# A change to a kernel

A Trainium2 kernel in raw Bass. Each change is traced through the code before it is run; then its result is given, and at the end why.

## The inputs

The reference program's inputs, by name, type and shape:

~~~text
L0_attn_x: float32 [16, 256, 128]
L0_attn_Wq: float32 [128, 128]
L0_attn_Wk: float32 [128, 128]
L0_attn_Wv: float32 [128, 128]
L0_attn_Wbeta: float32 [128, 4]
L0_attn_Wo: float32 [128, 128]
L0_attn_g_norm: float32 [32]
L0_ffn_W_r: float32 [128, 128]
L0_ffn_W_k: float32 [128, 128]
L0_ffn_W_v: float32 [128, 128]
L0_ffn_mu_r: float32 [128]
L0_ffn_mu_k: float32 [128]
L1_attn_Wq: float32 [8, 16, 128, 64]
L1_attn_bq: float32 [8, 16, 64]
L1_attn_Wk: float32 [8, 16, 128, 64]
L1_attn_bk: float32 [8, 16, 64]
L1_attn_Wv: float32 [8, 16, 128, 64]
L1_attn_bv: float32 [8, 16, 64]
L1_attn_Wo: float32 [8, 1024, 128]
L1_attn_bo: float32 [8, 128]
L1_attn_ln1_s: float32 [8, 128]
L1_attn_ln1_b: float32 [8, 128]
L1_attn_W1: float32 [8, 128, 512]
L1_attn_b1: float32 [8, 512]
L1_attn_W2: float32 [8, 512, 128]
L1_attn_b2: float32 [8, 128]
L1_attn_ln2_s: float32 [8, 128]
L1_attn_ln2_b: float32 [8, 128]
L1_ffn_weight: float32 [128, 128]
L1_ffn_ln_gamma: float32 [128]
L1_ffn_ln_beta: float32 [128]
L2_attn_Wq: float32 [128, 128]
L2_attn_bq: float32 [128]
L2_attn_Wk: float32 [128, 128]
L2_attn_bk: float32 [128]
L2_attn_Wv: float32 [128, 128]
L2_attn_bv: float32 [128]
L2_ffn_wi_w: float32 [512, 128]
L2_ffn_wo_w: float32 [128, 512]
L2_ffn_lora_As: float32 [8, 16, 128]
L2_ffn_lora_Bs: float32 [8, 512, 16]
L2_ffn_top_k_indices: int32 [2]
L2_ffn_top_k_values: float32 [2]
L3_attn_Wq: float32 [128, 128]
L3_attn_bq: float32 [128]
L3_attn_Wk: float32 [128, 128]
L3_attn_bk: float32 [128]
L3_attn_Wv: float32 [128, 128]
L3_attn_bv: float32 [128]
L3_attn_Wpos: float32 [128, 128]
L3_attn_Wout: float32 [128, 128]
L3_attn_bout: float32 [128]
L3_attn_u_bias: float32 [16, 8]
L3_attn_v_bias: float32 [16, 8]
L3_attn_ln_gamma: float32 [128]
L3_attn_ln_beta: float32 [128]
L3_ffn_w_gate: float32 [352, 128]
L3_ffn_w_up: float32 [352, 128]
L3_ffn_w_down: float32 [128, 352]
~~~

## The kernel

This version passes the check below. Parts that the changes do not touch are left out, as marked.

~~~python
import math
from contextlib import ExitStack
import concourse.bass as bass
import numpy as np
from concourse import mybir
F32 = mybir.dt.float32
I32 = mybir.dt.int32
ALU = mybir.AluOpType
ACT = mybir.ActivationFunctionType
AX = mybir.AxisListType
P = 128
B, T, D = 16, 256, 128
QT = 4
GT = QT * P
G = B * T // GT
NQ = GT // T
TQ = T // P
C_IDENT = 0
C_ONES = C_IDENT + P
C_UPPER = C_ONES + P
C_UPPER_EQ = C_UPPER + P
C_LEVEL = C_UPPER_EQ + P
LEVELS = 7
C_ROPE = C_LEVEL + LEVELS * P
C_COS = C_ROPE + T
C_SIN = C_COS + T
C_KEYS = C_SIN + T
C_EXPERT = C_KEYS + T
C_BLOCK = C_EXPERT + 1
C_NEGHALF = C_BLOCK + P
C_TINY = C_NEGHALF + 32
C_ALL = C_TINY + 1
ARENA = 25728
# ... lines 34 to 59 left out
class Ev:
    def __init__(self, ctx, nc, name, per=1, credit=0):
        self.sem, self.per, self.credit = ctx.enter_context(nc.semaphore(name)), per, credit
    def wait(self, eng, t, k=None):
        eng.wait_ge(self.sem, t * self.per + ((self.per if k is None else k) + self.credit))
    def wait_free(self, eng, t, k=None):
        eng.wait_ge(self.sem, t * self.per + (self.per if k is None else k))
    def grant(self, eng):
        eng.sem_inc(self.sem, self.credit)
def over_groups(eng, parts, gate=None, opening=None):
    most = max(lag for lag, _ in parts)
    first = most + most % 2
    def slot(s):
        if s == most and gate:
            gate()
        for lag, fn in parts:
            if 0 <= s - lag < G:
                fn(s - lag, (s - lag) % 2)
    if opening:
        opening()
    for s in range(first):
        slot(s)
    if most == first and gate:
        gate()
    with eng.Fori(0, (G - first) // 2) as j:
        if opening:
            opening()
        for v in range(2):
            for lag, fn in parts:
                fn(2 * j + (first + v - lag), (first + v - lag) % 2)
    for s in range(G, G + most):
        slot(s)
def over_layers(eng, layers, parts_of, hooks, opening=lambda: None):
    def slot(parts, s, low, high):
        for lag, fn in parts:
            if low <= s - lag < high:
                fn(s - lag, (s - lag) % 2)
    def one_layer(layer, low):
        parts = parts_of(layer)
        opening()
        for s in range(2):
            hooks[s](layer)
            slot(parts, s, low, G)
        hooks[2](layer)
        with eng.Fori(0, (G - 2) // 2) as j:
            opening()
            for v in range(2):
                for lag, fn in parts:
                    fn(2 * j + (2 + v - lag), (v - lag) % 2)
    one_layer(0, 0)
    with eng.Fori(1, layers) as layer:
        one_layer(layer, -G)
    parts = parts_of(layers - 1)
    opening()
    for s in range(G, G + 2):
        slot(parts, s, 0, G)
STAGES = ("ffn0", "attn0", "ffn0", "ffn1", "attn1", "ffn1", "ffn2", "attn2", "ffn2", "ffn3", "attn3", "ffn3")
def macaron(nc, A, out, stages=STAGES):
    ctx = ExitStack()
    with ctx:
        def sb(name, shape, dt=F32):
            return ctx.enter_context(nc.sbuf_tensor(name, shape, dt))
        def sem(name):
            return ctx.enter_context(nc.semaphore(name))
        grants = []
        def ev(name, per=1, credit=0, by=None):
            e = Ev(ctx, nc, name, per, credit)
            if credit:
                grants.append((by, e))
            return e
# ... lines 130 to 132 left out
            def scratch(name, shape):
                size = math.prod(shape[1:])
                at = taken.get(stage, 0)
                taken[stage] = at + size
                assert taken[stage] <= ARENA, (stage, name, taken[stage])
                a = arena[0:shape[0], at:at + size]
                if len(shape) > 2:
                    dims = "abcd"[:len(shape) - 1]
                    a = a.rearrange(f"p ({' '.join(dims)}) -> p {' '.join(dims)}", **dict(zip(dims, shape[1:])))
                return a
            return scratch
        bank = ctx.enter_context(nc.psum_tensor("bank", [P, 8, 512], F32))
# ... lines 145 to 154 left out
        def tiles(g):
            return x[:, bass.ds(g * QT, QT), :]
        def tile(g, q):
            return x[:, bass.ds(g * QT + q, 1), :].rearrange("p a d -> p (a d)")
# ... lines 159 to 171 left out
        xt_ready = ev("xt_ready", credit=2, by="scalar")
        def apart(eng):
            eng.sem_inc(passed[eng.engine], 1)
        def second_ln(n, eps, rep, apply_scale=None):
# ... lines 176 to 208 left out
            def t(g):
                return g + n * G
# ... lines 211 to 338 left out
        if "ffn1" in used:
# ... lines 340 to 359 left out
            LIMIT = float(np.float32(128.0) - np.float32(1e-5))
            MAGIC = 1.5 * 2.0 ** 23
# ... lines 362 to 548 left out
        BLOCK = 16
# ... lines 550 to 566 left out
        if "ffn3" in used:
            scratch = stage_memory("ffn3")
            NBH = QT * FF3 // BLOCK
# ... lines 570 to 752 left out
        def attn2(n, rep):
            stats_dve, rstd_pool, apply_dve, transpose_pe, copy_act = ln_steps(n, 1e-5)
            SC = 0.125
# ... lines 756 to 831 left out
            def exp_act(g, u):
                s = g + rep * G
                for b in range(NQ):
                    a2_negd.wait(nc.scalar, s, b + 1)
                    for i in range(TQ):
                        q = b * TQ + i
                        last = nc.scalar.activation(a2_p[:, q, :], bank[:, 5 + b, i * T:(i + 1) * T], ACT.Exp,
                                                    bias=a2_neg[:, q:q + 1], scale=SC,
                                                    accum_out=a2_sum[:, q:q + 1])
                    last.then_inc(a2_pr.sem, 1)
# ... lines 842 to 984 left out
                def fn(g, u):
                    s = g + rep * G
                    a0_tcopied.wait(nc.tensor, s)
                    if b:
                        a0_o_c.wait(nc.tensor, s, b)
                    for c in range(TQ):
                        at = slice((b * TQ + c) * P, (b * TQ + c + 1) * P)
                        for i in range(2):
                            last = nc.tensor.matmul(bank[:, 3 - i + 3 * c, :].rearrange("p (h t) -> p h t", h=H0),
                                                    a0_T[:, 1, at], a0_Z[:, i, :, at], start=True, stop=True)
                        last.then_inc(a0_gram.sem, 1)
                    for k in range(LEVELS):
                        for c in range(TQ):
                            j = (b * LEVELS + k) * TQ + c
                            if k:
                                a0_next.wait(nc.tensor, s, j - TQ + 1)
                            else:
                                a0_masked.wait(nc.tensor, s, b * TQ + c + 1)
                            for h in range(H0):
                                last = nc.tensor.matmul(bank[:, 2 + 3 * c, h * P:(h + 1) * P], a0_A[:, c, h, :],
                                                        a0_I[:, c, h, :] if k else ident, start=True, stop=True)
                            last.then_inc(a0_ax.sem, 1)
                        for c in range(TQ):
                            j = (b * LEVELS + k) * TQ + c
                            a0_axm.wait(nc.tensor, s, j + 1)
                            for h in range(H0):
                                if k < LEVELS - 1:
                                    nc.tensor.matmul(bank[:, 3 + 3 * c, h * P:(h + 1) * P],
                                                     a0_It[:, c, h, :] if k else ident, a0_X[:, c, h, :],
                                                     start=True, stop=True)
                                last = nc.tensor.matmul(bank[:, 4 + 3 * c, h * P:(h + 1) * P], a0_X[:, c, h, :],
                                                        a0_It[:, c, h, :] if k else ident, start=True, stop=True)
                            last.then_inc(a0_xax.sem, 1)
                    a0_next.wait(nc.tensor, s, (b + 1) * LEVELS * TQ)
                    q0, q1 = b * TQ, b * TQ + 1
                    for h in range(H0):
                        last = nc.tensor.matmul(bank[:, 2, h * DK0:(h + 1) * DK0], a0_It[:, 0, h, :],
                                                a0_vb[:, u, q0, st(h)], start=True, stop=True)
                    last.then_inc(a0_err_p.sem, 1)
                    a0_err_c.wait(nc.tensor, s, TQ * b + 1)
                    nc.tensor.matmul(bank[:, 3, 0:D], a0_qk[:, u, q0, D:2 * D], a0_err[:, 0, :],
                                     start=True, stop=True).then_inc(a0_S_p.sem, 1)
                    a0_S_c.wait(nc.tensor, s, b + 1)
                    nc.tensor.matmul(bank[:, 4, 0:D], a0_T[:, 2, q1 * P:(q1 + 1) * P], a0_S[:],
                                     start=True, stop=True).then_inc(a0_P_p.sem, 1)
                    a0_r_c.wait(nc.tensor, s, b + 1)
                    for h in range(H0):
                        last = nc.tensor.matmul(bank[:, 2, h * DK0:(h + 1) * DK0], a0_It[:, 1, h, :],
                                                a0_r[:, st(h)], start=True, stop=True)
                    last.then_inc(a0_err_p.sem, 1)
                    for h in range(H0):
                        nc.tensor.matmul(bank[:, 5, h * DK0:(h + 1) * DK0], a0_QK[:, 0, h, :], a0_err[:, 0, st(h)],
                                         start=True, stop=True)
                    a0_err_c.wait(nc.tensor, s, TQ * b + 2)
                    nc.tensor.matmul(bank[:, 5, D:2 * D], a0_T[:, 0, q1 * P:(q1 + 1) * P], a0_S[:],
                                     start=True, stop=False)
                    for h in range(H0):
                        last = nc.tensor.matmul(bank[:, 5, D + h * DK0:D + (h + 1) * DK0], a0_QK[:, 1, h, :],
                                                a0_err[:, 1, st(h)], start=False, stop=(h == H0 - 1))
                    last.then_inc(a0_o_p.sem, 1)
# ... lines 1045 to 1057 left out
                def fn(g, u):
                    s = g + rep * G
                    four = lambda a: a.rearrange("p (h t) -> p h t", h=H0)
                    for c in range(TQ):
                        a0_gram.wait(nc.vector, s, b * TQ + c + 1)
                        nc.vector.tensor_tensor(a0_A[:, c, :, :], four(bank[:, 2 + 3 * c, :]), mask(C_UPPER), ALU.mult)
                        nc.vector.tensor_tensor(a0_QK[:, c, :, :], four(bank[:, 3 + 3 * c, :]), mask(C_UPPER_EQ),
                                                ALU.mult).then_inc(a0_masked.sem, 1)
                    for k in range(LEVELS):
                        for c in range(TQ):
                            j = (b * LEVELS + k) * TQ + c
                            a0_ax.wait(nc.vector, s, j + 1)
                            nc.vector.tensor_tensor(a0_X[:, c, :, :], four(bank[:, 2 + 3 * c, :]),
                                                    mask(C_LEVEL + k * P), ALU.mult).then_inc(a0_axm.sem, 1)
                        for c in range(TQ):
                            j = (b * LEVELS + k) * TQ + c
                            a0_xax.wait(nc.vector, s, j + 1)
                            for i, (dst, on) in enumerate(((a0_I, k < LEVELS - 1), (a0_It, True))):
                                if on:
                                    old = dst[:, c, :, :] if k else mask(C_IDENT)
                                    last = nc.vector.tensor_tensor(dst[:, c, :, :], old,
                                                                   four(bank[:, 3 + i + 3 * c, :]), ALU.subtract)
                            last.then_inc(a0_next.sem, 1)
                    a0_err_p.wait(nc.vector, s, TQ * b + 1)
                    nc.vector.tensor_copy(a0_err[:, 0, :], bank[:, 2, 0:D]).then_inc(a0_err_c.sem, 1)
                    a0_S_p.wait(nc.vector, s, b + 1)
                    nc.vector.tensor_tensor(a0_S[:], bank[:, 3, 0:D], table[:, C_BLOCK:C_BLOCK + P], ALU.mult)\
                        .then_inc(a0_S_c.sem, 1)
                    a0_P_p.wait(nc.vector, s, b + 1)
                    nc.vector.tensor_tensor(a0_r[:], a0_vb[:, u, b * TQ + 1, :], bank[:, 4, 0:D], ALU.subtract)\
                        .then_inc(a0_r_c.sem, 1)
                    a0_err_p.wait(nc.vector, s, TQ * b + 2)
                    nc.vector.tensor_copy(a0_err[:, 1, :], bank[:, 2, 0:D]).then_inc(a0_err_c.sem, 1)
                    a0_o_p.wait(nc.vector, s, b + 1)
                    nc.vector.tensor_copy(a0_o[:, b * TQ:(b + 1) * TQ, :],
                                          bank[:, 5, 0:TQ * D].rearrange("p (q d) -> p q d", q=TQ))\
                        .then_inc(a0_o_c.sem, 1)
# ... lines 1095 to 1125 left out
            def program_pool(e):
                if n:
                    x_written.wait(e, n * G - 1)
                nc.gpsimd.memset(a0_Z[:], 0.0).then_inc(a0_zeroed, 1)
                over_groups(e, [(0, rstd_pool), (2, unit_pool), (3, out_pool)])
# ... lines 1131 to 1141 left out
        NL1, HK1, F1 = 8, 1024, 512
        NB1, NF1 = HK1 // P, F1 // P
        if "attn1" in used:
# ... lines 1145 to 1161 left out
            bv1 = sb("bv1", [P, NB1])
            b11 = sb("b11", [P, NF1])
            bd1 = sb("bd1", [P, 6])
# ... lines 1165 to 1175 left out
            a1_h = scratch("a1_h", [P, NF1, GT])
            a1_g2 = scratch("a1_g2", [P, GT])
            a1_r = scratch("a1_r", [P, 2, GT])
            a1_x1 = scratch("a1_x1", [P, GT])
            a1_st = scratch("a1_st", [P, 2, QT, 6])
            a1_mv = scratch("a1_mv", [P, 2, QT, 2])
            a1_rs = scratch("a1_rs", [P, 2, QT])
            a1_xn = scratch("a1_xn", [P, 2, QT, D])
            a1_fin = scratch("a1_fin", [P, 2, GT])
            a1_half0, a1_half1 = sem("a1_half0"), sem("a1_half1")
            a1_wo_loaded = sem("a1_wo_loaded")
            a1_mlp_loaded = sem("a1_mlp_loaded")
            a1_bias_qkv, a1_bias_y, a1_bias_mlp = sem("a1_bias_qkv"), sem("a1_bias_y"), sem("a1_bias_mlp")
            NP1 = 3 * NB1
            a1_proj = ev("a1_proj", per=NP1)
            a1_read = {"k": ev("a1_k_read", per=NB1, credit=NB1, by="scalar"),
# ... lines 1192 to 1200 left out
            a1_outd = ev("a1_outd", per=NB1, credit=4, by="tensor")
            a1_y_act = ev("a1_y_act", credit=1, by="scalar")
            a1_h_psum = ev("a1_h_psum", per=NF1)
            a1_h_act = ev("a1_h_act", per=NF1)
            a1_h2_psum = ev("a1_h2_psum", credit=1, by="tensor")
            a1_h2_act = ev("a1_h2_act", credit=2, by="scalar")
            a1_zt = ev("a1_zt", credit=G, by="scalar")
            a1_x1d = ev("a1_x1d")
            lns = []
            for i in (1, 2):
                lns.append({k: ev(f"a1_ln{i}_{k}", per=2 if k in ("stats", "rstd") else 1,
                                  credit=1 if k == "in" else 0, by="gpsimd") for k in
                            ("in", "turned", "stats", "rstd", "applied", "back")})
            a1_f_copied = ev("a1_f_copied", credit=2, by="gpsimd")
            a1_f_turned = ev("a1_f_turned", credit=2, by="tensor")
            RING1 = (2, 3, 4, 5, 7)
        def attn1(n, rep):
            stats_dve, rstd_pool, apply_dve, transpose_pe, _ = ln_steps(n, 1e-5)
            seqs = lambda a: [a[..., b * T:(b + 1) * T] for b in range(NQ)]
            def zT_of(g):
                if isinstance(g, int):
                    g = g % G
                return zT[:, bass.ds(g * GT, GT)]
            def first_act(g, u):
                xt_psum.wait(nc.scalar, g + n * G)
                apart(nc.scalar)
                nc.scalar.activation(zT_of(g), bank[:, u, :], ACT.Copy).then_inc(xt_ready.sem, 1)
            def weights_sync(sp):
                def one_layer(layer):
                    one = lambda k: A[f"L1_attn_{k}"][bass.ds(layer, 1)]
                    first = isinstance(layer, int)
                    H = HK1 // 2
                    for half, done in enumerate((a1_half0, a1_half1)):
                        if not first:
                            a1_proj.wait(sp, layer * G - 1, NP1 // 2 * (half + 1))
                        for k in "kqv":
                            src = one(f"W{k}").rearrange("l h d k -> d (l h) k")[:, 8 * half:8 * half + 8, :]
                            sp.dma_start(w1p[k][:, half * H:(half + 1) * H].rearrange("p (h k) -> p h k", h=8), src)\
                                .then_inc(done, 16)
                    if not first:
                        a1_outd.wait(sp, layer * G - 1)
                    sp.dma_start(wo1[:], one("Wo").rearrange("l (b p) d -> p (l b) d", p=P)).then_inc(a1_wo_loaded, 16)
                    if not first:
                        a1_h2_psum.wait(sp, layer * G - 1)
                    sp.dma_start(w1a[:], one("W1").rearrange("l d f -> d (l f)")).then_inc(a1_mlp_loaded, 16)
                    sp.dma_start(w1b[:], one("W2").rearrange("l (b p) d -> p (l b) d", p=P))\
                        .then_inc(a1_mlp_loaded, 16)
# ... lines 1248 to 1252 left out
            def steps(layer):
                def turn(g):
                    return layer * G + g
                def proj_pe(i):
                    def fn(g, u):
                        t = turn(g)
                        if i == 0:
                            a1_zt.wait_free(nc.tensor, t)
                        if i % 4 == 0 and isinstance(g, int):
                            nc.tensor.wait_ge((a1_half0, a1_half1)[i // 4], 48 * (layer + 1))
                        for j, k in enumerate("kqv"):
                            m = 3 * i + j
                            old = m - 5 if m >= 5 else m + NP1 - 4 if m < 4 else NP1 - 5
                            a1_read["kqv"[old % 3]].wait(nc.tensor, t if m >= 5 else t - 1, old // 3 + 1)
                            nc.tensor.matmul(bank[:, RING1[m % 5], :], w1p[k][:, i * P:(i + 1) * P], zT_of(g),
                                             start=True, stop=True).then_inc(a1_proj.sem, 1)
                    return fn
                def out_pe(i):
                    def fn(g, u):
                        t = turn(g)
                        a1_attd.wait(nc.tensor, t, i + 1)
                        if i == 0:
                            nc.tensor.wait_ge(a1_wo_loaded, 16 * (layer + 1))
                            a1_y_act.wait(nc.tensor, t - 1)
                            a1_h2_act.wait(nc.tensor, t - 2)
                        nc.tensor.matmul(bank[:, 6, :], wo1[:, i, :], a1_att[:, i % 4, :],
                                         start=(i == 0), stop=(i == NB1 - 1)).then_inc(a1_outd.sem, 1)
                    return fn
                def mlp_pe(g, u):
                    t = turn(g)
                    before = isinstance(g, int) and g < 0
                    nc.tensor.wait_ge(a1_mlp_loaded, 32 * (layer if before else layer + 1))
                    a1_x1d.wait(nc.tensor, t)
                    a1_zt.wait(nc.tensor, t - 1)
                    for i in range(NF1):
                        if i >= 2:
                            a1_h_act.wait(nc.tensor, t, i - 1)
                        nc.tensor.matmul(bank[:, i % 2, :], w1a[:, i * P:(i + 1) * P], a1_x1[:],
                                         start=True, stop=True).then_inc(a1_h_psum.sem, 1)
                    a1_y_act.wait(nc.tensor, t if isinstance(g, int) and g == G - 1 else t + 1)
                    for i in range(NF1):
                        a1_h_act.wait(nc.tensor, t, i + 1)
                        last = nc.tensor.matmul(bank[:, 6, :], w1b[:, i, :], a1_h[:, i, :],
                                                start=(i == 0), stop=(i == NF1 - 1))
                    last.then_inc(a1_h2_psum.sem, 1)
                def turn_in_pe(i):
                    def fn(g, u):
                        lns[i]["in"].wait(nc.tensor, turn(g))
                        for q in range(QT):
                            last = nc.tensor.transpose(bank[:, i, q * P:(q + 1) * P], a1_r[:, i, q * P:(q + 1) * P],
                                                       ident)
                        last.then_inc(lns[i]["turned"].sem, 1)
                    return fn
                def turn_back_pe(i):
                    def fn(g, u):
                        lns[i]["applied"].wait(nc.tensor, turn(g))
                        for q in range(QT):
                            last = nc.tensor.transpose(bank[:, i, q * P:(q + 1) * P], a1_xn[:, i, q, :], ident)
                        last.then_inc(lns[i]["back"].sem, 1)
                    return fn
                def exp_act(i):
                    def fn(g, u):
                        t = turn(g)
                        k, q = (bank[:, RING1[(3 * i + j) % 5], :] for j in range(2))
                        a1_proj.wait(nc.scalar, t, 3 * i + 1)
                        a1_read["v"].wait(nc.scalar, t, i - 1)
                        nc.scalar.activation(a1_ek[:, i % 2, :], k, ACT.Exp, bias=bqk[:, 0, i:i + 1])
                        nc.scalar.activation(a1_kf[:, i % 2, :], k, ACT.Relu, bias=bqk[:, 0, i:i + 1])\
                            .then_inc(a1_read["k"].sem, 1)
                        a1_proj.wait(nc.scalar, t, 3 * i + 2)
                        nc.scalar.activation(a1_eq[:, i % 2, :], q, ACT.Exp, bias=bqk[:, 1, i:i + 1])\
                            .then_inc(a1_qexp.sem, 1)
                    return fn
                def inv_act(i):
                    def fn(g, u):
                        t = turn(g)
                        a1_qfd.wait(nc.scalar, t, i + 1)
                        a1_attd.wait_free(nc.scalar, t, i + 1)
                        for q in range(NQ):
                            last = nc.scalar.activation(seqs(a1_z[:, i % 4, :])[q], seqs(a1_qf[:, i % 4, :])[q],
                                                        ACT.Ln, bias=table[:, C_TINY:C_TINY + 1],
                                                        scale=a1_ksum[:, i % 4, q:q + 1])
                        last.then_inc(a1_ln.sem, 1)
                        a1_ln.wait(nc.scalar, t, i + 1)
                        nc.scalar.activation(a1_z[:, i % 4, :], a1_z[:, i % 4, :], ACT.Exp, scale=-1.0)\
                            .then_inc(a1_inv.sem, 1)
                    return fn
                def gelu_table_act(g, u):
                    nc.scalar.preload_act_table_set("gelu_apprx_tanh_and_others")
                def y_act(g, u):
                    t = turn(g)
                    a1_outd.wait(nc.scalar, t)
                    lns[0]["in"].wait_free(nc.scalar, t)
                    nc.scalar.activation(a1_g[:], bank[:, 6, :], ACT.Gelu_apprx_tanh, bias=bd1[:, 0:1])\
                        .then_inc(a1_y_act.sem, 1)
                def h_act(g, u):
                    t = turn(g)
                    for i in range(NF1):
                        a1_h_psum.wait(nc.scalar, t, i + 1)
                        if i == 0:
                            a1_h2_psum.wait_free(nc.scalar, t)
                        nc.scalar.activation(a1_h[:, i, :], bank[:, i % 2, :], ACT.Gelu_apprx_tanh,
                                             bias=b11[:, i:i + 1]).then_inc(a1_h_act.sem, 1)
                    a1_h2_psum.wait(nc.scalar, t)
                    lns[1]["in"].wait_free(nc.scalar, t)
                    nc.scalar.activation(a1_g2[:], bank[:, 6, :], ACT.Gelu_apprx_tanh, bias=bd1[:, 3:4])\
                        .then_inc(a1_h2_act.sem, 1)
                def exp_table_act(g, u):
                    nc.scalar.preload_act_table_set("natural_log_exp_and_others")
                def back_act(i):
                    def fn(g, u):
                        t = turn(g)
                        lns[i]["back"].wait(nc.scalar, t)
                        if i == 0:
                            lns[1]["in"].wait_free(nc.scalar, t)
                            nc.scalar.activation(a1_x1[:], bank[:, 0, :], ACT.Identity, bias=bd1[:, 2:3],
                                                 scale=bd1[:, 1:2]).then_inc(a1_x1d.sem, 1)
                        else:
                            apart(nc.scalar)
                            nc.scalar.activation(zT_of(g), bank[:, 1, :], ACT.Identity, bias=bd1[:, 5:6],
                                                 scale=bd1[:, 4:5]).then_inc(a1_zt.sem, 1)
                    return fn
                def feature_dve(i):
                    def fn(g, u):
                        t = turn(g)
                        b = [bank[:, RING1[(3 * i + j) % 5], :] for j in range(3)]
                        a1_read["k"].wait(nc.vector, t, i + 1)
                        for q in range(NQ):
                            last = nc.vector.scalar_tensor_tensor(
                                seqs(a1_kf[:, i % 2, :])[q], seqs(a1_ek[:, i % 2, :])[q], 1.0,
                                seqs(a1_kf[:, i % 2, :])[q], ALU.min, ALU.add,
                                accum_out=a1_ksum[:, i % 4, q:q + 1])
                        last.then_inc(a1_kfd.sem, 1)
                        a1_qexp.wait(nc.vector, t, i + 1)
                        nc.vector.tensor_scalar(a1_eq[:, i % 2, :], a1_eq[:, i % 2, :], 1.0, -1.0, ALU.min, ALU.add)\
                            .then_inc(a1_qmin.sem, 1)
                        a1_qmin.wait(nc.vector, t, i + 1)
                        nc.vector.scalar_tensor_tensor(a1_qf[:, i % 4, :], b[1], bqk[:, 1, i:i + 1],
                                                       a1_eq[:, i % 2, :], ALU.add, ALU.max)\
                            .then_inc(a1_read["q"].sem, 1)
                        a1_proj.wait(nc.vector, t, 3 * i + 3)
                        a1_kfd.wait(nc.vector, t, i + 1)
                        for q in range(NQ):
                            last = nc.vector.scalar_tensor_tensor(
                                seqs(a1_kv_terms[:])[q], seqs(b[2])[q], bv1[:, i:i + 1],
                                seqs(a1_kf[:, i % 2, :])[q], ALU.add, ALU.mult,
                                accum_out=a1_kv[:, i % 4, q:q + 1])
                        last.then_inc(a1_read["v"].sem, 1)
                    return fn
                def att_dve(i):
                    def fn(g, u):
                        t = turn(g)
                        a1_read["v"].wait(nc.vector, t, i + 1)
                        a1_inv.wait(nc.vector, t, i + 1)
                        a1_outd.wait_free(nc.vector, t, i + 1)
                        for q in range(NQ):
                            last = nc.vector.scalar_tensor_tensor(
                                seqs(a1_att[:, i % 4, :])[q], seqs(a1_qf[:, i % 4, :])[q], a1_kv[:, i % 4, q:q + 1],
                                seqs(a1_z[:, i % 4, :])[q], ALU.mult, ALU.mult)
                        last.then_inc(a1_attd.sem, 1)
                    return fn
                def norm_stats_dve(i):
                    def fn(g, u):
                        t, e = turn(g), lns[i]
                        e["turned"].wait(nc.vector, t)
                        for q in range(QT):
                            last = nc.vector.bn_stats(a1_st[:, i, q, :], bank[:, i, q * P:(q + 1) * P])
                        last.then_inc(e["stats"].sem, 1)
                        e["stats"].wait(nc.vector, t, 1)
                        apart(nc.vector)
                        for q in range(QT):
                            last = nc.vector.bn_aggr(a1_mv[:, i, q, :], a1_st[:, i, q, :])
                        last.then_inc(e["stats"].sem, 1)
                    return fn
                def norm_dve(i):
                    def fn(g, u):
                        t, e = turn(g), lns[i]
                        e["rstd"].wait(nc.vector, t)
                        for q in range(QT):
                            last = nc.vector.tensor_scalar(a1_xn[:, i, q, :], bank[:, i, q * P:(q + 1) * P],
                                                           a1_mv[:, i, q, 0:1], a1_rs[:, i, q:q + 1],
                                                           ALU.subtract, ALU.mult)
                        last.then_inc(e["applied"].sem, 1)
                    return fn
                def query_pool(i):
                    def fn(g, u):
                        t = turn(g)
                        a = a1_qf[:, i % 4, :]
                        a1_read["q"].wait(nc.gpsimd, t, i + 1)
                        apart(nc.gpsimd)
                        nc.gpsimd.tensor_scalar(a, a, 1.0, 1.0, ALU.add, ALU.mult).then_inc(a1_qfd.sem, 1)
                    return fn
                def residual_pool(i):
                    def fn(g, u):
                        t = turn(g)
                        if i == 0:
                            a1_y_act.wait(nc.gpsimd, t)
                            nc.gpsimd.tensor_tensor(a1_r[:, 0, :], a1_g[:], zT_of(g), ALU.add)\
                                .then_inc(lns[0]["in"].sem, 1)
                        else:
                            a1_h2_act.wait(nc.gpsimd, t)
                            nc.gpsimd.tensor_tensor(a1_r[:, 1, :], a1_g2[:], a1_x1[:], ALU.add)\
                                .then_inc(lns[1]["in"].sem, 1)
                    return fn
                def norm_rstd_pool(i):
                    def fn(g, u):
                        t, e = turn(g), lns[i]
                        e["stats"].wait(nc.gpsimd, t)
                        apart(nc.gpsimd)
                        nc.gpsimd.tensor_scalar(a1_rs[:, i, :], a1_mv[:, i, :, 1], 1e-6, 1.0, ALU.add, ALU.mult)\
                            .then_inc(e["rstd"].sem, 1)
                        e["rstd"].wait(nc.gpsimd, t, 1)
                        nc.gpsimd.tensor_tensor(a1_rs[:, i, :], a1_rs[:, i, :], neghalf[:, 0:QT], ALU.pow)\
                            .then_inc(e["rstd"].sem, 1)
                    return fn
                pe, act, dve, pool = [], [], [], []
                def of(parts, fn, i):
                    parts.append((0, fn(i)) if i >= 0 else (1, fn(i + NB1)))
                for w in range(NB1):
# ... lines 1472 to 1476 left out
                    of(dve, att_dve, w - 2)
                    of(pool, query_pool, w - 1)
                    if w == 2:
                        pe.append((2, mlp_pe))
                        act += [(1, gelu_table_act), (1, y_act), (2, h_act), (1, exp_table_act)]
                        pool += [(1, residual_pool(0)), (2, residual_pool(1))]
                    if w == 3:
                        pe += [(1, turn_in_pe(0)), (2, turn_in_pe(1))]
                        dve += [(1, norm_stats_dve(0)), (2, norm_stats_dve(1))]
                    if w == 4:
                        pool += [(1, norm_rstd_pool(0)), (2, norm_rstd_pool(1))]
                    if w == 5:
                        dve += [(1, norm_dve(0)), (2, norm_dve(1))]
                    if w == 6:
                        pe += [(1, turn_back_pe(0)), (2, turn_back_pe(1))]
                        act += [(1, back_act(0)), (2, back_act(1))]
                return pe, act, dve, pool
            NO_HOOKS = [lambda layer: None] * 3
            def fin_pool(g, u):
                a1_f_turned.wait_free(nc.gpsimd, g)
                nc.gpsimd.tensor_copy(a1_fin[:, u, :], zT_of(g)).then_inc(a1_f_copied.sem, 1)
            def fin_pe(g, u):
                a1_f_copied.wait(nc.tensor, g)
                x_written.wait_free(nc.tensor, g + n * G)
                for q in range(QT):
                    last = nc.tensor.transpose(bank[:, 2 + u, q * P:(q + 1) * P], a1_fin[:, u, q * P:(q + 1) * P],
                                               ident)
                last.then_inc(a1_f_turned.sem, 1)
            def fin_dve(g, u):
                a1_f_turned.wait(nc.vector, g)
                nc.vector.tensor_tensor(tiles(g), bank[:, 2 + u, :].rearrange("p (q d) -> p q d", q=QT), tiles(g),
                                        ALU.add).then_inc(x_written.sem, 1)
# ... lines 1509 to 1515 left out
            def program_act(e):
                if n:
                    x_written.wait(e, n * G - 1)
                over_groups(e, [(0, first_act)])
                def bias(done):
                    def hook(layer):
                        e.wait_ge(done, layer + 1)
                        apart(e)
                    return hook
                over_layers(e, NL1, lambda layer: steps(layer)[1],
                            [bias(a1_bias_qkv), bias(a1_bias_y), bias(a1_bias_mlp)],
                            lambda: nc.scalar.preload_act_table_set("natural_log_exp_and_others"))
            def program_dve(e):
                over_groups(e, [(0, stats_dve), (1, apply_dve)])
                def per_d(first, layer):
                    return cols_d[:].rearrange("p (k l) -> p k l", l=NL1)[:, first:first + 3, bass.ds(layer, 1)]\
                        .rearrange("p k l -> p (k l)")
                def bias_qkv(layer):
                    if not isinstance(layer, int):
                        a1_qexp.wait(e, layer * G - 1)
                        a1_read["v"].wait(e, layer * G - 1)
                    nc.vector.tensor_copy(bqk[:], cols_qk[:].rearrange("p (j l b) -> p j l b", j=2, l=NL1)
                                          [:, :, bass.ds(layer, 1), :].rearrange("p j l b -> p j (l b)"))
                    nc.vector.tensor_copy(bv1[:], cols_v1[:, bass.ds(layer * NB1, NB1)]).then_inc(a1_bias_qkv, 1)
                    e.wait_ge(a1_bias_qkv, layer + 1)
                def bias_y(layer):
                    if not isinstance(layer, int):
                        a1_x1d.wait(e, layer * G - 1)
                    nc.vector.tensor_copy(bd1[:, 0:3], per_d(0, layer)).then_inc(a1_bias_y, 1)
                def bias_mlp(layer):
                    if not isinstance(layer, int):
                        a1_zt.wait(e, layer * G - 1)
                    nc.vector.tensor_copy(b11[:], cols_v1[:, bass.ds(NL1 * NB1 + layer * NF1, NF1)])
                    nc.vector.tensor_copy(bd1[:, 3:6], per_d(3, layer)).then_inc(a1_bias_mlp, 1)
                over_layers(e, NL1, lambda layer: steps(layer)[2], [bias_qkv, bias_y, bias_mlp])
                over_groups(e, [(0, fin_dve)])
            def program_pool(e):
                over_groups(e, [(0, rstd_pool)])
                xt_ready.wait(e, n * G + G - 1)
                over_layers(e, NL1, lambda layer: steps(layer)[3], NO_HOOKS)
                a1_zt.wait(e, NL1 * G - 1)
                over_groups(e, [(0, fin_pool)])
            programs["sync"].append(weights_sync)
# ... lines 1559 to 1563 left out
        if "attn3" in used:
# ... lines 1565 to 1634 left out
            def attn3_weights_dve(dve):
# ... lines 1636 to 1643 left out
                dve.wait_ge(a3_w, 4)
            def attn3_weights_pe(pe):
                pe.wait_ge(a3_w, 3)
                for j in range(3):
# ... lines 1648 to 1657 left out
        def attn3(n, rep):
# ... lines 1659 to 1661 left out
            SC = DH3 ** -0.5
# ... lines 1663 to 1788 left out
            def norm_dve(s, w):
                a3_exp.wait(nc.vector, s, w + 1)
                nc.vector.reciprocal(a3_inv[:, w % 4, :], a3_sum[:, w % 4, :]).then_inc(a3_invd.sem, 1)
                a3_invd.wait(nc.vector, s, w + 1)
                for i in range(TQ):
                    last = nc.vector.tensor_scalar(a3_p[:, w % 4, i, :], a3_p[:, w % 4, i, :],
                                                   a3_inv[:, w % 4, i:i + 1], None, ALU.mult)
                last.then_inc(a3_norm.sem, 1)
# ... lines 1797 to 1857 left out
            def program_dve(e):
                over_groups(e, [(0, stats_dve), (1, apply_dve), (1, stats2_dve), (2, apply2_dve),
                                (4, swap_dve), (4, proj_dve), (5, finish_dve), (4, main_dve)])
# ... lines 1861 to 1966 left out
_OUT = (B, T, D)
def kernel(**inputs):
# ... lines 1969 to 1972 left out
    for name, a in {**inputs, "table": host_table()}.items():
        a = np.ascontiguousarray(a)
        arrays[f"in_{name}_dram"] = a
        args[name] = nc.dram_tensor(f"in_{name}_dram", a.shape, mybir.dt.from_np(a.dtype), kind="ExternalInput").ap()
    out = nc.dram_tensor("out_dram", _OUT, F32, kind="ExternalOutput").ap()
# ... lines 1978 to 1981 left out
~~~

## The check

Each version is built for the chip and then run in the instruction-level simulator with its race detector on. The run must end, and the outputs must be finite and agree with the reference within bounds. A version can fail by a data race, a semaphore race, a deadlock, NaN or inf, wrong values, a read of memory that it has not written, or a refusal by the build. The simulator fills memory that was never written with NaN and refuses most reads of bytes that still belong to an earlier tile. The race detector takes semaphore waits and drains, with what follows from them, as order. Queue order serves between TensorE's matmuls and transposes, except in the row-tile case below; on another engine it does not order a compute instruction's write after an earlier compute instruction's read, whatever the distance. It also counts as data races, when nothing orders them, two engines on one PSUM bank and 32-partition quadrant, reads included; two matmuls from different row tiles of one tiling mode into one bank and quadrant; and two Pool instructions in which different Q7 cores both read or both write the same 16 partitions, the cores being counted from each operand's start partition. A wait on an engine's compute instruction covers its earlier compute instructions. Most reads of SBUF or PSUM bytes last written under another tensor's name are refused, padding included.

## Change 1, to the kernel above

~~~diff
--- before.py
+++ after.py
@@ -97,21 +97,20 @@
     def one_layer(layer, low):
         parts = parts_of(layer)
         opening()
-        for s in range(2):
+        for s in range(4):
             hooks[s](layer)
             slot(parts, s, low, G)
-        hooks[2](layer)
-        with eng.Fori(0, (G - 2) // 2) as j:
+        with eng.Fori(0, (G - 4) // 2) as j:
             opening()
             for v in range(2):
                 for lag, fn in parts:
-                    fn(2 * j + (2 + v - lag), (v - lag) % 2)
+                    fn(2 * j + (4 + v - lag), (v - lag) % 2)
     one_layer(0, 0)
     with eng.Fori(1, layers) as layer:
         one_layer(layer, -G)
     parts = parts_of(layers - 1)
     opening()
-    for s in range(G, G + 2):
+    for s in range(G, G + max(lag for lag, _ in parts)):
         slot(parts, s, 0, G)
 STAGES = ("ffn0", "attn0", "ffn0", "ffn1", "attn1", "ffn1", "ffn2", "attn2", "ffn2", "ffn3", "attn3", "ffn3")
 def macaron(nc, A, out, stages=STAGES):
@@ -1176,16 +1175,15 @@
             a1_h = scratch("a1_h", [P, NF1, GT])
             a1_g2 = scratch("a1_g2", [P, GT])
             a1_r = scratch("a1_r", [P, 2, GT])
-            a1_x1 = scratch("a1_x1", [P, GT])
+            a1_x1 = scratch("a1_x1", [P, 2, GT])
             a1_st = scratch("a1_st", [P, 2, QT, 6])
             a1_mv = scratch("a1_mv", [P, 2, QT, 2])
             a1_rs = scratch("a1_rs", [P, 2, QT])
             a1_xn = scratch("a1_xn", [P, 2, QT, D])
-            a1_fin = scratch("a1_fin", [P, 2, GT])
             a1_half0, a1_half1 = sem("a1_half0"), sem("a1_half1")
             a1_wo_loaded = sem("a1_wo_loaded")
             a1_mlp_loaded = sem("a1_mlp_loaded")
-            a1_bias_qkv, a1_bias_y, a1_bias_mlp = sem("a1_bias_qkv"), sem("a1_bias_y"), sem("a1_bias_mlp")
+            a1_bias = sem("a1_bias")
             NP1 = 3 * NB1
             a1_proj = ev("a1_proj", per=NP1)
             a1_read = {"k": ev("a1_k_read", per=NB1, credit=NB1, by="scalar"),
@@ -1209,11 +1207,11 @@
             lns = []
             for i in (1, 2):
                 lns.append({k: ev(f"a1_ln{i}_{k}", per=2 if k in ("stats", "rstd") else 1,
-                                  credit=1 if k == "in" else 0, by="gpsimd") for k in
+                                  credit=i if k == "in" else 0, by="gpsimd") for k in
                             ("in", "turned", "stats", "rstd", "applied", "back")})
             a1_f_copied = ev("a1_f_copied", credit=2, by="gpsimd")
             a1_f_turned = ev("a1_f_turned", credit=2, by="tensor")
-            RING1 = (2, 3, 4, 5, 7)
+            RING1 = (2, 3, 4, 5)
         def attn1(n, rep):
             stats_dve, rstd_pool, apply_dve, transpose_pe, _ = ln_steps(n, 1e-5)
             seqs = lambda a: [a[..., b * T:(b + 1) * T] for b in range(NQ)]
@@ -1262,9 +1260,9 @@
                             nc.tensor.wait_ge((a1_half0, a1_half1)[i // 4], 48 * (layer + 1))
                         for j, k in enumerate("kqv"):
                             m = 3 * i + j
-                            old = m - 5 if m >= 5 else m + NP1 - 4 if m < 4 else NP1 - 5
-                            a1_read["kqv"[old % 3]].wait(nc.tensor, t if m >= 5 else t - 1, old // 3 + 1)
-                            nc.tensor.matmul(bank[:, RING1[m % 5], :], w1p[k][:, i * P:(i + 1) * P], zT_of(g),
+                            old = (m - 4) % NP1
+                            a1_read["kqv"[old % 3]].wait(nc.tensor, t if m >= 4 else t - 1, old // 3 + 1)
+                            nc.tensor.matmul(bank[:, RING1[m % 4], :], w1p[k][:, i * P:(i + 1) * P], zT_of(g),
                                              start=True, stop=True).then_inc(a1_proj.sem, 1)
                     return fn
                 def out_pe(i):
@@ -1274,27 +1272,31 @@
                         if i == 0:
                             nc.tensor.wait_ge(a1_wo_loaded, 16 * (layer + 1))
                             a1_y_act.wait(nc.tensor, t - 1)
-                            a1_h2_act.wait(nc.tensor, t - 2)
                         nc.tensor.matmul(bank[:, 6, :], wo1[:, i, :], a1_att[:, i % 4, :],
                                          start=(i == 0), stop=(i == NB1 - 1)).then_inc(a1_outd.sem, 1)
                     return fn
-                def mlp_pe(g, u):
+                def inner_pe(g, u):
                     t = turn(g)
                     before = isinstance(g, int) and g < 0
                     nc.tensor.wait_ge(a1_mlp_loaded, 32 * (layer if before else layer + 1))
                     a1_x1d.wait(nc.tensor, t)
-                    a1_zt.wait(nc.tensor, t - 1)
+                    a1_zt.wait(nc.tensor, t - 2)
                     for i in range(NF1):
                         if i >= 2:
                             a1_h_act.wait(nc.tensor, t, i - 1)
-                        nc.tensor.matmul(bank[:, i % 2, :], w1a[:, i * P:(i + 1) * P], a1_x1[:],
+                        nc.tensor.matmul(bank[:, i % 2, :], w1a[:, i * P:(i + 1) * P], a1_x1[:, u, :],
                                          start=True, stop=True).then_inc(a1_h_psum.sem, 1)
-                    a1_y_act.wait(nc.tensor, t if isinstance(g, int) and g == G - 1 else t + 1)
-                    for i in range(NF1):
+                def outer_pe(i):
+                    def fn(g, u):
+                        t = turn(g)
                         a1_h_act.wait(nc.tensor, t, i + 1)
-                        last = nc.tensor.matmul(bank[:, 6, :], w1b[:, i, :], a1_h[:, i, :],
+                        if i == 0:
+                            a1_h2_act.wait(nc.tensor, t - 1)
+                        last = nc.tensor.matmul(bank[:, 7, :], w1b[:, i, :], a1_h[:, i, :],
                                                 start=(i == 0), stop=(i == NF1 - 1))
-                    last.then_inc(a1_h2_psum.sem, 1)
+                        if i == NF1 - 1:
+                            last.then_inc(a1_h2_psum.sem, 1)
+                    return fn
                 def turn_in_pe(i):
                     def fn(g, u):
                         lns[i]["in"].wait(nc.tensor, turn(g))
@@ -1313,7 +1315,7 @@
                 def exp_act(i):
                     def fn(g, u):
                         t = turn(g)
-                        k, q = (bank[:, RING1[(3 * i + j) % 5], :] for j in range(2))
+                        k, q = (bank[:, RING1[(3 * i + j) % 4], :] for j in range(2))
                         a1_proj.wait(nc.scalar, t, 3 * i + 1)
                         a1_read["v"].wait(nc.scalar, t, i - 1)
                         nc.scalar.activation(a1_ek[:, i % 2, :], k, ACT.Exp, bias=bqk[:, 0, i:i + 1])
@@ -1353,9 +1355,11 @@
                             a1_h2_psum.wait_free(nc.scalar, t)
                         nc.scalar.activation(a1_h[:, i, :], bank[:, i % 2, :], ACT.Gelu_apprx_tanh,
                                              bias=b11[:, i:i + 1]).then_inc(a1_h_act.sem, 1)
+                def h2_act(g, u):
+                    t = turn(g)
                     a1_h2_psum.wait(nc.scalar, t)
-                    lns[1]["in"].wait_free(nc.scalar, t)
-                    nc.scalar.activation(a1_g2[:], bank[:, 6, :], ACT.Gelu_apprx_tanh, bias=bd1[:, 3:4])\
+                    lns[1]["in"].wait(nc.scalar, t - 1)
+                    nc.scalar.activation(a1_g2[:], bank[:, 7, :], ACT.Gelu_apprx_tanh, bias=bd1[:, 3:4])\
                         .then_inc(a1_h2_act.sem, 1)
                 def exp_table_act(g, u):
                     nc.scalar.preload_act_table_set("natural_log_exp_and_others")
@@ -1365,7 +1369,7 @@
                         lns[i]["back"].wait(nc.scalar, t)
                         if i == 0:
                             lns[1]["in"].wait_free(nc.scalar, t)
-                            nc.scalar.activation(a1_x1[:], bank[:, 0, :], ACT.Identity, bias=bd1[:, 2:3],
+                            nc.scalar.activation(a1_x1[:, u, :], bank[:, 0, :], ACT.Identity, bias=bd1[:, 2:3],
                                                  scale=bd1[:, 1:2]).then_inc(a1_x1d.sem, 1)
                         else:
                             apart(nc.scalar)
@@ -1375,7 +1379,7 @@
                 def feature_dve(i):
                     def fn(g, u):
                         t = turn(g)
-                        b = [bank[:, RING1[(3 * i + j) % 5], :] for j in range(3)]
+                        b = [bank[:, RING1[(3 * i + j) % 4], :] for j in range(3)]
                         a1_read["k"].wait(nc.vector, t, i + 1)
                         for q in range(NQ):
                             last = nc.vector.scalar_tensor_tensor(
@@ -1451,7 +1455,7 @@
                                 .then_inc(lns[0]["in"].sem, 1)
                         else:
                             a1_h2_act.wait(nc.gpsimd, t)
-                            nc.gpsimd.tensor_tensor(a1_r[:, 1, :], a1_g2[:], a1_x1[:], ALU.add)\
+                            nc.gpsimd.tensor_tensor(a1_r[:, 1, :], a1_g2[:], a1_x1[:, u, :], ALU.add)\
                                 .then_inc(lns[1]["in"].sem, 1)
                     return fn
                 def norm_rstd_pool(i):
@@ -1477,29 +1481,31 @@
                     of(dve, att_dve, w - 2)
                     of(pool, query_pool, w - 1)
                     if w == 2:
-                        pe.append((2, mlp_pe))
-                        act += [(1, gelu_table_act), (1, y_act), (2, h_act), (1, exp_table_act)]
-                        pool += [(1, residual_pool(0)), (2, residual_pool(1))]
+                        pe.append((2, inner_pe))
+                        act += [(1, gelu_table_act), (3, h2_act), (1, y_act), (2, h_act), (1, exp_table_act)]
+                        pool += [(3, residual_pool(1)), (1, residual_pool(0))]
+                    if w >= NB1 - NF1:
+                        pe.append((2, outer_pe(w - (NB1 - NF1))))
                     if w == 3:
-                        pe += [(1, turn_in_pe(0)), (2, turn_in_pe(1))]
-                        dve += [(1, norm_stats_dve(0)), (2, norm_stats_dve(1))]
+                        pe += [(3, turn_in_pe(1)), (1, turn_in_pe(0))]
+                        dve += [(3, norm_stats_dve(1)), (1, norm_stats_dve(0))]
                     if w == 4:
-                        pool += [(1, norm_rstd_pool(0)), (2, norm_rstd_pool(1))]
+                        pool += [(3, norm_rstd_pool(1)), (1, norm_rstd_pool(0))]
                     if w == 5:
-                        dve += [(1, norm_dve(0)), (2, norm_dve(1))]
+                        dve += [(3, norm_dve(1)), (1, norm_dve(0))]
                     if w == 6:
-                        pe += [(1, turn_back_pe(0)), (2, turn_back_pe(1))]
-                        act += [(1, back_act(0)), (2, back_act(1))]
+                        pe += [(3, turn_back_pe(1)), (1, turn_back_pe(0))]
+                        act += [(3, back_act(1)), (1, back_act(0))]
                 return pe, act, dve, pool
-            NO_HOOKS = [lambda layer: None] * 3
+            NO_HOOKS = [lambda layer: None] * 4
             def fin_pool(g, u):
                 a1_f_turned.wait_free(nc.gpsimd, g)
-                nc.gpsimd.tensor_copy(a1_fin[:, u, :], zT_of(g)).then_inc(a1_f_copied.sem, 1)
+                nc.gpsimd.tensor_copy(a1_r[:, u, :], zT_of(g)).then_inc(a1_f_copied.sem, 1)
             def fin_pe(g, u):
                 a1_f_copied.wait(nc.tensor, g)
                 x_written.wait_free(nc.tensor, g + n * G)
                 for q in range(QT):
-                    last = nc.tensor.transpose(bank[:, 2 + u, q * P:(q + 1) * P], a1_fin[:, u, q * P:(q + 1) * P],
+                    last = nc.tensor.transpose(bank[:, 2 + u, q * P:(q + 1) * P], a1_r[:, u, q * P:(q + 1) * P],
                                                ident)
                 last.then_inc(a1_f_turned.sem, 1)
             def fin_dve(g, u):
@@ -1517,13 +1523,13 @@
                 if n:
                     x_written.wait(e, n * G - 1)
                 over_groups(e, [(0, first_act)])
-                def bias(done):
+                def bias(k):
                     def hook(layer):
-                        e.wait_ge(done, layer + 1)
+                        e.wait_ge(a1_bias, 4 * layer + k)
                         apart(e)
                     return hook
                 over_layers(e, NL1, lambda layer: steps(layer)[1],
-                            [bias(a1_bias_qkv), bias(a1_bias_y), bias(a1_bias_mlp)],
+                            [bias(1), bias(2), bias(3), bias(4)],
                             lambda: nc.scalar.preload_act_table_set("natural_log_exp_and_others"))
             def program_dve(e):
                 over_groups(e, [(0, stats_dve), (1, apply_dve)])
@@ -1536,18 +1542,22 @@
                         a1_read["v"].wait(e, layer * G - 1)
                     nc.vector.tensor_copy(bqk[:], cols_qk[:].rearrange("p (j l b) -> p j l b", j=2, l=NL1)
                                           [:, :, bass.ds(layer, 1), :].rearrange("p j l b -> p j (l b)"))
-                    nc.vector.tensor_copy(bv1[:], cols_v1[:, bass.ds(layer * NB1, NB1)]).then_inc(a1_bias_qkv, 1)
-                    e.wait_ge(a1_bias_qkv, layer + 1)
+                    nc.vector.tensor_copy(bv1[:], cols_v1[:, bass.ds(layer * NB1, NB1)]).then_inc(a1_bias, 1)
+                    e.wait_ge(a1_bias, 4 * layer + 1)
                 def bias_y(layer):
                     if not isinstance(layer, int):
                         a1_x1d.wait(e, layer * G - 1)
-                    nc.vector.tensor_copy(bd1[:, 0:3], per_d(0, layer)).then_inc(a1_bias_y, 1)
-                def bias_mlp(layer):
+                    nc.vector.tensor_copy(bd1[:, 0:3], per_d(0, layer)).then_inc(a1_bias, 1)
+                def bias_inner(layer):
+                    if not isinstance(layer, int):
+                        a1_h_act.wait(e, layer * G - 1)
+                    nc.vector.tensor_copy(b11[:], cols_v1[:, bass.ds(NL1 * NB1 + layer * NF1, NF1)])\
+                        .then_inc(a1_bias, 1)
+                def bias_outer(layer):
                     if not isinstance(layer, int):
                         a1_zt.wait(e, layer * G - 1)
-                    nc.vector.tensor_copy(b11[:], cols_v1[:, bass.ds(NL1 * NB1 + layer * NF1, NF1)])
-                    nc.vector.tensor_copy(bd1[:, 3:6], per_d(3, layer)).then_inc(a1_bias_mlp, 1)
-                over_layers(e, NL1, lambda layer: steps(layer)[2], [bias_qkv, bias_y, bias_mlp])
+                    nc.vector.tensor_copy(bd1[:, 3:6], per_d(3, layer)).then_inc(a1_bias, 1)
+                over_layers(e, NL1, lambda layer: steps(layer)[2], [bias_qkv, bias_y, bias_inner, bias_outer])
                 over_groups(e, [(0, fin_dve)])
             def program_pool(e):
                 over_groups(e, [(0, rstd_pool)])
~~~

### Trace

1. Hunks in order, with G = 8, NQ = 2, NB1 = 8, NF1 = 4, NP1 = 24.
 - `over_layers`: four hooked prologue slots, loop over slots 4..7, tail of max-lag slots.
 - Scratch: `a1_x1` becomes [P,2,512]; `a1_fin` goes; three bias semaphores become `a1_bias`.
 - `lns` "in" credit becomes 1 and 2.
 - `RING1` becomes banks 2..5, modulo 4, with `old = (m - 4) % NP1`.
 - `out_pe` loses its `a1_h2_act` wait. `mlp_pe` splits into `inner_pe` (banks 0/1) and `outer_pe(i)` (bank 7).
 - `h2_act` splits from `h_act`; `a1_x1` is indexed by u.
 - Second-norm parts move to lag 3; `outer_pe` goes at w = 4..7.
 - `fin_*` use `a1_r`; the bias hooks become four.

2. Slots. Prologue s = 0..3, then `Fori(0, (G - 4) // 2)` makes 2 trips: 4,5 and 6,7. At s = 0 of layer 1, lag 3 gives g = -3, turn 5, u = 1, which matches 5 % 2. The middle trip j = 0, v = 0, lag 3 gives g = 1, u = 1. The tail is s = 8, 9, 10, so lag 3 finishes g = 5, 6, 7. No turn is skipped or repeated.

3. Does the scratch fit? `a1_x1` adds 512 words and `a1_fin` frees 1024, so the sum falls by 512 words. The freed `a1_fin` role goes to `a1_r`: `fin_pool` starts after `a1_zt.wait(e, NL1 * G - 1)`, the last `back_act(1)`, which follows the last `turn_in_pe(1)` read. That is ordered.

4. Ring of 4. 24 % 4 = 0, so a bank's previous user is m - 4. For m = 0: old 20, v, count 7 at t - 1; m = 3: old 23, v, count 8; m = 4: old 0, k, count 1 at t; m = 23: old 19, k, count 7. The q bank is also read by ACT, but `a1_qmin` follows `a1_qexp` before `a1_read["q"]` rises. Proj(i) needs only v(i-2), k(i-1), q(i-1), so no cycle arises among the printed parts.

5. Bias semaphore. DVE alone increments `a1_bias`; values 4·layer+1..4 match ACT's waits at slots 0..3. `b11` is rewritten at slot 2 after `a1_h_act.wait(e, layer * G - 1)`, whose last `h_act` runs in slot 1. `bd1[:, 3:6]` is rewritten at slot 3 after `a1_zt` of turn layer·8-1, done in slot 2 at lag 3. These close.

6. `a1_x1[:, u]`. `back_act(0)` of turn t waits `lns[1]["in"]` >= t+1 with credit 2, so t-1 residuals, through turn t-2, are done. Residual t-2 itself follows `h2_act`, hence the PE reads. `h2_act`'s `wait(t - 1)` needs t+2, so residual t-1 has read `a1_g2`. Both close.

7. Bank 7 and `a1_h`. `outer_pe(0)` waits `a1_h2_act` for t-1, the previous reader; `h_act` waits `a1_h2_psum.wait_free(t)`, needing outer t-1. Bank 6 needs only `a1_y_act.wait(nc.tensor, t - 1)` now that `h2_act` reads bank 7. All close. The `mlp_loaded` wait uses 32·layer for g < 0 and 32·(layer+1) otherwise; `outer_pe` follows its `inner_pe` on the PE queue.

8. Banks 0/1 entering `inner_pe`. In slot s it handles t = s-2. Bank 0's last reader is `back_act(0)` of s-2, closed by `a1_x1d.wait(nc.tensor, t)`. Bank 1's is `back_act(1)` of s-4 in slot s-1, closed by `a1_zt.wait(nc.tensor, t - 2)`. Good.

9. Banks 0/1 leaving `inner_pe`. `h_act` reads `bank[:, i % 2, :]`: i = 2 reads bank 0, i = 3 reads bank 1. The wait in `inner_pe` for i = 3 is `a1_h_act.wait(nc.tensor, t, i - 1)`, count 2, so PE has seen only h_act 0 and 1. The next writers of the banks are the transposes at w = 3, `pe += [(3, turn_in_pe(1)), (1, turn_in_pe(0))]`, into banks 1 and 0. The old `mlp_pe` waited for all four `a1_h_act` before leaving w = 2; now those waits sit in `outer_pe(0..3)`, at w = 4..7, after the transposes. What else orders h_act 2 and 3 first?

10. The waits of the transposes. `turn_in_pe(0)` in slot s waits the residual of turn s-1, which waits `a1_y_act`. The ACT list is `(3, h2_act), (1, y_act), (2, h_act)`: `y_act` precedes `h_act`, so it covers none of its reads. `turn_in_pe(1)` waits the residual of s-3, from `h2_act`, which is earlier still. Neither closes it.

11. Waits between on PE. Could proj(3) close it? It needs v(1), k(2), q(2), from exp_act and feature 0..2. The lines that place these parts are left out. However, `bias_qkv` waits all of `a1_qexp` and v reads for the previous layer before DVE enters slot 0, while ACT's slot-0 hook waits for that same bias. An exp_act at lag 1 would therefore hang the passing code, so exp_act(i) sits at w = i. Exp_act(2) is appended before the w == 2 block, so before `h_act`. `out_pe(0)` waits `a1_attd`, hence att(0) at DVE's w = 2 and inv_act(0); the latter's place is left out. Only a place at w = 3, one window after the attention step that consumes it, would cover `h_act`. `a1_y_act.wait(t - 1)` again precedes `h_act`.

12. Concrete case: layer 0, slot 2, t = 0. PE ends inner i = 3 after h_act 1; ACT still has h_act 2 on bank 0 and 3 on bank 1. PE goes through w = 3 and writes bank 0 with `turn_in_pe(0)` for turn 1, whose input comes from the already finished `y_act`. In slot 3, `turn_in_pe(1)` similarly writes bank 1. The Trainium skill's PSUM page says that a TensorE write with a ScalarE read on one bank and quadrant is unarbitrated and raises a collision, so an explicit wait is needed.

13. Weighing: slots, credits, ring, biases and buffers close. The displaced `a1_h_act` waits leave the norm transposes unordered against the last two `h_act` reads of banks 0/1. The unordered pair is present whatever the timing, unless the unseen inv_act placement happens to cover it. The forecast is a data race on PSUM.

Verdict before the run: it fails with a data race (chance of passing: 21 in 100).

### Result

The version failed with a data race.

~~~text
PsumBankConflict: PSUM bank conflict (core 0): Activation READ(bank) and the earlier PE WRITE(bank) both use PSUM bank 0, partitions 0-31, and nothing orders them: the earlier instruction is PE instruction #3682 and engine Activation is only synchronized with PE instructions through #3673.
Prior Instruction I-2896 :  PE Matmult out=[dt.float32@bank_set+384:[[4096, 128], [1, 128]]] in=[dt.float32@const_table_set:[[2594, 128], [1, 128]], dt.float32@arena_set+22416:[[25728, 128], [1, 128]]] start_tensor_calc=True stop_tensor_calc=True is_transpose=True tile_size=(128, 128) tile_position=(0, 0)  update:S[a1_ln1_turned]++1
Current Instruction I-21406 : ACT Activation wait:S[a1_h_psum]>=3 out=[dt.float32@arena_set+20496:[[25728, 128], [1, 512]]] in=[dt.float32@bank_set:[[4096, 128], [1, 512]], dt.float32@b11_set+2:[[4, 128], [1, 1]], 1, 0] func=ActivationFunctionType.Gelu_apprx_tanh  update:S[a1_h_act]++1
~~~

## Trying a fix

Step 9 found it. PE #3682, the `turn_in_pe(0)` transpose updating `a1_ln1_turned`, writes bank 0; the ACT instruction waiting `a1_h_psum` >= 3 is `h_act` at i = 2, turn 0, and ACT is synchronized with PE only through #3673. Bank 1 has the same gap at i = 3.

~~~diff
--- before.py
+++ after.py
@@ -1287,4 +1287,5 @@
                         nc.tensor.matmul(bank[:, i % 2, :], w1a[:, i * P:(i + 1) * P], a1_x1[:, u, :],
                                          start=True, stop=True).then_inc(a1_h_psum.sem, 1)
+                    a1_h_act.wait(nc.tensor, t)
                 def outer_pe(i):
                     def fn(g, u):
~~~

The wait asks for all four `h_act` completions of turn t before PE leaves `inner_pe`, so both norm transposes follow the last reads of banks 0 and 1. No cycle appears: the matmul at i = 3 already needs ACT inside this `h_act`, and its `a1_h2_psum.wait_free` needs only `outer_pe` of t - 1, queued earlier. The main risk is a fault hidden behind this one, in left-out placements or the bank 7 handover. Chance of passing: 87 in 100.

The patched version passed the check.

The run confirms that the one wait removes the reported race, and the check finds no second fault behind it; the patched version was not run on a chip. It cures the fault for banks 0 and 1, though no run tested bank 1 alone. It gives up the overlap of the last two `h_act` activations with any PE work between `inner_pe` and the transposes. The same waits in `outer_pe` are now redundant.

## Why change 1 failed

A quadrant of a PSUM bank may pass to another engine's writer only after its last reader, and a wait placed for one consumer does not cover the reads that come after the count it names. In the kernel before the change, the second loop of `mlp_pe` ran `a1_h_act.wait(nc.tensor, t, i + 1)` for all four i at w == 2, ahead of both transposes.

The check states the rule. The Trainium skill's PSUM page agrees for the chip: nothing arbitrates such a pair, an error is raised and reads go wrong. On a chip the run could go wrong; it was not run there.

The trace in hindsight. The forecast of the trace was right. Steps 9 and 10 decided it, and step 12 named the reported pair.

Step 4 is false in "m = 23: old 19, k, count 7": 19 % 3 = 1 selects q, with count 7. Its closing rule, q(i-1), was right.

Step 11 rested on left-out lines for where `inv_act` and `out_pe` stand. The first result settles that nothing there covers the `turn_in_pe(0)` write. The bank 1 pair of step 12 is not in the message; the wait in the patched version orders it too.

To carry over. When a block that waits on every reader of a PSUM bank is split and its second half moved later, check each writer of that bank now lying between the halves for a wait covering the last reads.
